# A change to a kernel

A Trainium2 kernel in raw Bass. Each change is traced through the code before it is run; then its result is given, and at the end why.

## The inputs

From the reference program:

~~~python
kernel_name = 'mk_seq_postln_d1_jaxref_r4_fa05a4'
~~~

The reference program's inputs, by name, type and shape:

~~~text
L0_attn_x: float32 [8, 1024, 256]
L0_attn_Wq: float32 [256, 256]
L0_attn_bq: float32 [256]
L0_attn_Wk: float32 [256, 256]
L0_attn_bk: float32 [256]
L0_attn_Wv: float32 [256, 256]
L0_attn_bv: float32 [256]
L0_attn_Wo: float32 [256, 256]
L0_attn_bo: float32 [256]
L0_ffn_router_w0: float32 [256, 32]
L0_ffn_wg0: float32 [32, 256, 128]
L0_ffn_wu0: float32 [32, 256, 128]
L0_ffn_wd0: float32 [32, 128, 256]
L0_ffn_router_w1: float32 [256, 32]
L0_ffn_wg1: float32 [32, 256, 128]
L0_ffn_wu1: float32 [32, 256, 128]
L0_ffn_wd1: float32 [32, 128, 256]
~~~

## The kernel

This version passes the check below. Parts that the changes do not touch are left out, as marked.

~~~python
import numpy as np
import math
import concourse.bass as bass
from concourse import mybir
from contextlib import ExitStack
F32, BF16, I32, U32 = mybir.dt.float32, mybir.dt.bfloat16, mybir.dt.int32, mybir.dt.uint32
F32R = mybir.dt.float32r
ALU, ACT, AX = mybir.AluOpType, mybir.ActivationFunctionType, mybir.AxisListType
P = 128
L, D, H, DH = 1024, 256, 16, 16
DC = D // P
G = 4
HALF = 512
KC = L // P
UPB = H // G
STEPS = (L // HALF) * KC
SPB = UPB * STEPS
LEAD = STEPS + 6
# ... lines 19 to 33 left out
NE, HID, NG, TOPK = 32, 128, 2, 2
# ... lines 35 to 42 left out
    at, out = 0, {}
# ... lines 44 to 54 left out
    return run
def schedule(nb):
    b_jobs, a_jobs = {}, {}
    put = lambda jobs, t, *job: jobs.setdefault(t, []).append(job)
    for b in range(nb):
# ... lines 60 to 66 stand in the diff
        for i in range(KC):
            put(b_jobs, start - 7 + i, "V", b, i)
        if b == nb - 1:
            continue
        at = chain_at(nb, b)
        for i in range(KC):
            put(a_jobs, at["O"] + i, "O", b, i)
        for i in range(KC // 2):
            put(b_jobs, at["T"] + i // at["rate"], "T", b, i)
            put(a_jobs, at["L"] + i // at["rate"], "L", b, i)
        put(a_jobs, at["R"], "R", b)
    put(a_jobs, chain_at(nb, nb - 2)["E"], "E")
    return b_jobs, a_jobs
# ... lines 80 to 87 stand in the diff
                  rank_sums=50, choices=52, table=53, E=55)
        rate = 2
    return dict({name: end + t for name, t in at.items()}, rate=rate)
def list_at(nb, b, t):
# ... lines 92 to 98 stand in the diff
NSET = 5
SPILL = 3 * P
LISTS = NG * TOPK
QUARTERS = 4
QUARTER = L // QUARTERS
HEADS, LONE_HEADS = (0, 2, 1, 3), (0, 1, 2, 3)
MAX_STEPS, NORM_STEPS, TOP_STEPS, ROUTE_STEPS, RANK_STEPS = 2, 2 * KC + 13, 2 * KC * NG + 2, 8, 11
# ... lines 106 to 113 stand in the diff
AHEAD = 8
NGU, HT_LAG, DOWN_LAG = 3, 2, 3
TWO_Y = OWNER_AT[1] + 4
def home(nb):
    return nb * L - 2 * P
# ... lines 119 to 124 left out
def program(nc, nb, dram, cols, width):
    b_jobs, a_jobs = schedule(nb)
    n_steps = SPB * nb
    first = min(b_jobs)
    steps_end = n_steps + PV_LAG
    n_units = UPB * nb
    n_blank = NG * NE // BLANK
    heads_of = lambda t: HEADS if t + LEAD < n_steps else LONE_HEADS
# ... lines 133 to 138 left out
    for t in range(first, steps_end):
        if 0 <= t < n_steps:
# ... lines 141 to 143 left out
        for job in b_jobs.get(t, []):
            b_no[job] = nb_all
            nb_all += 1
        if 0 <= t + LEAD < n_steps:
            a_no[("A", t + LEAD)] = na_all
            na_all += 2
        for job in a_jobs.get(t, []):
            a_no[job] = na_all
            na_all += 1
        if t + LEAD == n_steps - 1:
            b_lone, a_lone = nb_all, na_all
    with ExitStack() as ctx:
        ps = lambda name, shape: ctx.enter_context(nc.psum_tensor(name, shape, F32))
        sem = lambda name: ctx.enter_context(nc.semaphore(name))
        class Region:
            def __init__(self, at, end):
                self.at, self.end = at, end
            def tensor(self, name, shape, dt=F32):
                t = nc.alloc_sbuf_tensor_at(name + "_sb", shape, dt, offset=self.at)
                self.at += -(-math.prod(shape[1:]) * (2 if dt == BF16 else 4) // 32) * 32
                assert self.at <= self.end, (name, self.at, self.end)
                return t
        kept = Region(SBUF_FROM, SBUF_TO)
        sb = kept.tensor
# ... lines 168 to 178 left out
        WGU, WD, WE = NE * DC * 2 * HID, D, NE // WCHUNK
# ... lines 180 to 183 left out
        sb = w0.tensor
        x_t = sb("x_t", [P, DC, L])
        w_q, w_k, w_v = (sb(n, [P, DC, D]) for n in ("w_q", "w_k", "w_v"))
# ... lines 187 to 193 left out
        w_o = sb("w_o", [P, DC, D])
# ... lines 195 to 200 left out
        sb = w1.tensor
# ... lines 202 to 205 left out
        y = sb("y", [P, KC, D])
# ... lines 207 to 226 left out
        sb = attn.tensor
# ... lines 228 to 232 left out
        bo_row = sb("bo_row", [P, D])
# ... lines 234 to 240 left out
        x1_of = lambda b: x1_cols(parts[0][:, :, :].rearrange("p n l -> p (n l)") if b < nb - 2 else v_sb[b % 2][:, 0:KC * D])
        first_k_swapped = y[:, 0:L // D, :].rearrange("p t d -> p (t d)")
# ... lines 243 to 271 left out
        s_pool, s_mask = sem("pool_step"), sem("upper_parts_made")
# ... lines 273 to 287 left out
        con = lambda name: consts[:, cols[name][0]:cols[name][0] + cols[name][1]]
        pool_no = {}
        k_step = lambda b, c: SPB * b + (-48, -16)[c]
        pool_order = []
        for b in range(nb):
            for c in range(DC):
# ... lines 294 to 300 stand in the diff
                    pool_order.append((list_at(nb, b, t)[0], "list", (b, t)))
        pool_order.sort(key=lambda x: x[0])
        count = 0
        for _, name, args in pool_order:
            pool_no[(name, args)] = count
            count += {"split": SPLIT_STEPS if args != (0, 0) else 0, "bias_y": 1, "norm_o": 2 * DC, "choose": 0, "rank_sums": 0, "list": 0}[name]
        norm_o_done = lambda b: pool_no[("norm_o", (b,))] + 2 * DC
        split_done = lambda n: pool_no[("split", divmod(n, DC))] + SPLIT_STEPS
        def wait_split(eng, n):
            if n == 0:
                eng.wait_ge(s_low, 2)
            else:
                eng.wait_ge(s_pool, split_done(n))
        listed_before = lambda b, t: 16 * (LISTS * (b * KC // 2 + (t // 2 if b < nb - 2 else 0)) + (TOPK * (t // 2) if b == nb - 2 else 0))
# ... lines 315 to 321 left out
        def rotate(eng, b, c, which):
            at = pool_no[("split", (b, c))] + 3 * which
# ... lines 324 to 327 left out
            eng.tensor_tensor(f[:, :], f[:, :], trig[:, 0, :], ALU.mult).then_inc(s_pool, 1)
            eng.tensor_tensor(swapped, swapped, trig[:, 1, :], ALU.mult).then_inc(s_pool, 1)
            eng.wait_ge(s_pool, at + 2)
            eng.tensor_tensor(f[:, :], f[:, :], swapped, ALU.add).then_inc(s_pool, 1)
        def lower(eng, b, c, which):
# ... lines 333 to 338 left out
            eng.tensor_tensor(parts[which][:, 1, :], feat[which][:, :], parts[which][:, 0, :],
                              ALU.subtract).then_inc(s_pool, 1)
        def upper(vec, b, c, which):
            n = b * DC + c
            vec.wait_ge(s_pool, pool_no[("split", (b, c))] + 3 * (which + 1))
# ... lines 344 to 368 left out
        def norm_o(eng, b):
            at = pool_no[("norm_o", (b,))]
            eng.wait_ge(s_oraw, 16 * (G + 1) * UPB * (b + 1))
            eng.wait_ge(s_den, 16 * (2 + H) * (b + 1))
            for c in range(DC):
                o = o_feat[b % 2][:, c, :]
                eng.tensor_tensor(o, o, o_den[:, c, :], ALU.mult).then_inc(s_pool, 1)
                eng.wait_ge(s_pool, at + 2 * c + 1)
                eng.tensor_scalar(o, o, bias[:, 2, c:c + 1], None, ALU.add).then_inc(s_pool, 1)
        def choose(pool, b):
# ... lines 379 to 392 left out
        def rank_sums(pool, b):
            at = RANK_STEPS * b
            get = lambda x: x.rearrange("p (g e t) -> p g e t", g=NG, t=KC)
# ... lines 396 to 400 left out
            pool.tensor_tensor(get(totals[:, :]), get(totals[:, :]),
                              keep["counts"][:, b, :, :].unsqueeze(3).to_broadcast([P, NG, NE, KC]), ALU.add).then_inc(s_rank, 1)
            pool.wait_ge(s_rank, at + 4)
            pool.tensor_tensor(keep["counts"][:, b + 1, :, :], keep["counts"][:, b, :, :],
                              get(incl[:, :])[:, :, :, KC - 1], ALU.add).then_inc(s_rank, 1)
            pool.wait_ge(s_rank, at + 5)
            pool.tensor_tensor(rr, rr, get(totals[:, :]).rearrange("p g e t -> p g t e"), ALU.add).then_inc(s_rank, 1)
# ... lines 408 to 411 left out
        def o_out(eng, u):
            b, g = divmod(u, UPB)
            eng.wait_ge(s_ocp, 2 * (u + 1))
            if g == 0 and b >= 2:
                eng.wait_ge(s_afill, a_no[("O", b - 2, KC - 1)] + 1)
# ... lines 417 to 422 left out
        def spread_inverse(eng, b, heads):
            if b:
                eng.wait_ge(s_pool, norm_o_done(b - 1))
# ... lines 426 to 443 left out
        def attention_sync(sp):
# ... lines 445 to 451 left out
            def swap(b, c, which):
                sp.wait_ge(s_bdrain, b_no[("QK"[which], b, c, QUARTERS - 1)] + 1)
                if which == 1:
                    sp.wait_ge(s_pool, pool_no[("split", (b, c))] + 3)
# ... lines 456 to 467 left out
            def parts_out(b, c, which):
# ... lines 469 to 471 left out
                else:
                    sp.wait_ge(s_pool, pool_no[("split", (b, c))] + 7 + which)
# ... lines 474 to 512 left out
            def den_out(b):
# ... lines 514 to 529 left out
            def residual(b):
                if b:
                    sp.wait_ge(s_x1, 16 * b)
                    sp.wait_ge(s_bfill, b_no[("T", b - 1, KC // 2 - 1)] + 1)
# ... lines 534 to 536 left out
            def x1_out(b):
                sp.wait_ge(s_scaled, KC * (b + 1))
                sp.dma_start(dram["x1"][b * L:(b + 1) * L, :].rearrange("(t p) d -> p t d", p=P),
                             y[:, :, :]).then_inc(s_x1, 16)
            def stage_in(b, t):
# ... lines 542 to 545 left out
                sp.dma_start(stage[t % 2][:, :, 0:D], dram["x1"][m * P:(m + 1) * P, :].unsqueeze(1).to_broadcast([P, TOPK, D])
                             ).then_inc(s_stage[t % 2], 16)
            def first_gate_up(c):
                sp.wait_ge(s_bfill, b_no[("V", nb - 1, KC - 1)] + 1)
                sp.wait_ge(s_pool, split_done(nb * DC - 1))
# ... lines 551 to 554 left out
            def first_down(c):
                if c < 4:
                    sp.wait_ge(s_bfill, b_no[("S", STEPS * (n_units - 1) - 1, heads_of(STEPS * (n_units - 1) - 1)[-1])] + 1)
                elif c < 6:
                    sp.wait_ge(s_afill, a_no[("O", nb - 2, KC - 1)] + 1)
# ... lines 560 to 565 left out
            turns = []
            for i in range(n_blank):
                turns.append(((i + 1) * (n_steps - 8) / (n_blank + 1) + 0.5, 9, blank, (i,)))
            for b in range(nb):
                for c in range(DC):
                    t = k_step(b, c)
                    if (b, c) == (0, 0):
                        turns.append((t + 1, 0, first_swap, ()))
                    else:
                        turns.append((t + 1, 0, swap, (b, c, 0)))
                        turns.append((t + 3, 0, swap, (b, c, 1)))
                    turns.append((t + 13, 0, parts_out, (b, c, 0)))
                    turns.append((t + 14, 0, parts_out, (b, c, 1)))
                    for g in (2 * c, 2 * c + 1):
                        u = UPB * b + g
                        if u:
                            turns.append((max(t + 15, STEPS * (u - 2) + 1), 1, stack, (u,)))
                        else:
                            turns.append((t + 12, 0, first_stack, ()))
# ... lines 585 to 591 stand in the diff
                        at, rate = list_at(nb, b, t)
                        turns.append((at - 1.5 * LISTS / rate, 7, stage_in, (b, t)))
            for u in range(n_units):
                turns.append((STEPS * u - 3, 2, max_row, (u,)))
                if u + 1 < n_units:
                    turns.append((STEPS * (u + 1) + 2, 3, o_out, (sp, u)))
            start = SPB * (nb - 1)
            for c, at in enumerate((5, 8, 11, 14, 17, 20, 33, 35)):
                turns.append((start + at, 8, first_gate_up, (c,)))
            for c, at in ((4, 37), (5, 38), (6, 46), (7, 47), (0, 49), (1, 50), (2, 51), (3, 52)):
                turns.append((start + at, 8, first_down, (c,)))
            turns.append((n_steps - 0.5, 9, first_rows, ()))
            turns.sort(key=lambda x: (x[0], x[1]))
            for _, _, transfer, args in turns:
                transfer(*args)
        def attention_gpsimd(pool):
            for i in range(NSTK):
                for n, lo in enumerate((SIDE // 2, SIDE + SIDE // 2)):
# ... lines 610 to 620 left out
            for _, name, args in pool_order:
                if name == "split" and args == (0, 0):
                    wait_split(pool, 0)
                elif name == "split":
# ... lines 625 to 628 left out
                elif name == "bias_y":
                    b, = args
                    pool.wait_ge(s_y, 16 * (b + 1))
                    pool.tensor_tensor(y[:, :, :], y[:, :, :], bo_row[:, :].unsqueeze(1).to_broadcast([P, KC, D]),
                                       ALU.add).then_inc(s_pool, 1)
                elif name == "norm_o":
                    norm_o(pool, *args)
                elif name == "choose":
                    choose(pool, *args)
                elif name == "rank_sums":
                    rank_sums(pool, *args)
                elif name == "list":
# ... lines 641 to 647 left out
                    pool.tensor_copy(rows[:, :, D:ROW].bitcast(I32), keep["place"][:, :, m:m + 1]).then_inc(s_marked, 1)
                    pool.wait_ge(s_marked, m + 1)
                    step, rate = list_at(nb, b, t)
                    for n, (g, kk) in enumerate((g, kk) for g in range(NG if b < nb - 2 else 1) for kk in range(TOPK)):
                        pool.wait_ge(s_pv, min(step - 1 + n // rate, n_steps))
                        scatter_rows(pool, rows[:, kk, :], g, kk, listed[:, kk, g, at:at + 1], dram).then_inc(s_list[t % 2], 16)
        def attention_scalar(act):
# ... lines 655 to 669 left out
            def values(b, i):
                src = arrived()
                if b >= 2:
                    act.wait_ge(s_pv, SPB * (b - 1))
                act.activation(v_sb[b % 2][:, i * H * VW:(i + 1) * H * VW].rearrange("p (h d) -> p h d", d=VW)[:, :, 0:DH],
                               src[:, 0:D].rearrange("p (h d) -> p h d", d=DH), ACT.Copy).then_inc(s_bdrain, 1)
            def columns(b, i):
# ... lines 677 to 679 left out
                else:
                    act.wait_ge(s_pv, SPB * (b + 1))
# ... lines 682 to 691 left out
            for t in range(first, steps_end):
                if t == k_step(0, 0) + 1:
                    first_stack()
                for k in range(2):
                    if 0 <= t < n_steps:
                        for j in heads_of(t)[2 * k:2 * k + 2]:
# ... lines 698 to 700 left out
                            act.activation(probs[t % NPR][:, j, :], src[:, :], ACT.Exp,
                                           scale=float(DH) ** -0.5).then_inc(s_bdrain, 1)
                    n = t - PV_LAG
                    if k == 0 and 0 <= n < n_steps and n % KC == KC - 1:
# ... lines 705 to 709 left out
                for name, *args in b_jobs.get(t, []):
                    if name in ("Q", "K"):
                        features("QK".index(name), *args)
                    elif name == "V":
                        values(*args)
                    elif name == "T":
# ... lines 716 to 718 left out
                for b in range(nb - 1):
                    at = chain_at(nb, b)
                    i, n = t - at["scale"], 1 if at["rate"] == 1 else 4
                    if 0 <= i < KC // n:
                        act.wait_ge(s_norm, NORM_STEPS * (b + 1))
                        for a in range(n * i, n * i + n):
                            act.activation(y[:, a, :], y[:, a, :], ACT.Identity, bias=shift[:, a:a + 1],
                                           scale=rstd[:, a:a + 1]).then_inc(s_scaled, 1)
# ... lines 727 to 729 left out
        def attention_tensor(pe):
# ... lines 731 to 785 left out
            def project_out(b, i):
                out = a_tile()
                pe.wait_ge(s_pool, norm_o_done(b))
                for c in range(DC):
                    ins = pe.matmul(out[:, 0, 0:D], o_feat[b % 2][:, c, i * P:(i + 1) * P], w_o[:, c, :],
                                    start=c == 0, stop=c == DC - 1)
                ins.then_inc(s_afill, 1)
            def route(b, i):
                out = a_tile()
                pe.wait_ge(s_bdrain, b_no[("T", b, i)] + 1)
                for a in range(2):
                    for dc in range(DC):
                        ins = pe.matmul(out[:, 0, a * NG * NE:(a + 1) * NG * NE], x1_of(b)[:, 2 * i + a, dc, :], router[:, dc, :],
                                        start=dc == 0, stop=dc == DC - 1)
                ins.then_inc(s_afill, 1)
            def count(b):
                out = a_tile()
                pe.wait_ge(s_route, ROUTE_STEPS * (b + 1))
                for half, lhs in enumerate((ones_bf, tri_bf)):
# ... lines 805 to 835 left out
            def pv(t, lo, hi):
# ... lines 837 to 839 left out
                if lo == 0:
                    pe.wait_ge(s_bdrain, b_no[("S", t, heads_of(t)[-1])] + 1)
                    if t % SPB == 0:
# ... lines 843 to 852 left out
            for t in range(first, steps_end):
                if t == 0:
                    pe.wait_ge(s_set, NSET)
                ta = t + LEAD
                in_a, in_b = 0 <= ta < n_steps, 0 <= t < n_steps
                for k in range(2):
# ... lines 859 to 864 left out
                    if 0 <= t - PV_LAG < n_steps:
                        if in_a and 0 < (t - PV_LAG) % KC < KC - 1 and not b_jobs.get(t) and not a_jobs.get(t):
                            pv(t - PV_LAG, k * HALF // 2, (k + 1) * HALF // 2)
                        elif k == 0:
                            pv(t - PV_LAG, 0, HALF)
                for name, *args in b_jobs.get(t, []):
                    if name in ("Q", "K"):
                        features("QK".index(name), *args)
                    elif name == "V":
                        values(*args)
                    elif name == "T":
# ... lines 876 to 878 left out
                if k_step(0, 0) <= t < k_step(0, 0) + UNREAD or (-LEAD <= t < 0 and t not in b_jobs):
                    unread()
                for name, *args in a_jobs.get(t, []):
                    if name == "O":
                        project_out(*args)
                    elif name == "L":
                        route(*args)
                    elif name == "R":
# ... lines 887 to 889 left out
        def attention_vector(vec):
# ... lines 891 to 895 left out
            def add_heads(b, i):
                src = arrived()
                vec.wait_ge(s_pool, pool_no[("bias_y", (b,))] + 1)
                vec.tensor_tensor(y[:, i, :], src[:, 0, 0:D], y[:, i, :], ALU.add).then_inc(s_adrain, 1)
# ... lines 900 to 912 left out
            def split_max(u):
# ... lines 914 to 916 left out
                vec.tensor_scalar(max_parts[:, :, 0, :].bitcast(I32), maxima[u % 2][:, :, :].bitcast(I32), TOP12, None,
                                  ALU.bitwise_and).then_inc(s_max, 1)
                vec.wait_ge(s_max, MAX_STEPS * u + 1)
                vec.tensor_tensor(max_parts[:, :, 1, :], maxima[u % 2][:, :, :], max_parts[:, :, 0, :],
                                  ALU.subtract).then_inc(s_max, 1)
# ... lines 922 to 928 stand in the diff
                yield 6
            def norm(b):
                at = NORM_STEPS * b
# ... lines 932 to 938 stand in the diff
                    yield 1
                vec.wait_ge(s_norm, at + 2 * KC)
                yield from inverse_root(vec, s_norm, at + 2 * KC, mean_var[:, :, 1], rstd, half_var, newton)
                vec.wait_ge(s_norm, at + 2 * KC + 12)
                vec.scalar_tensor_tensor(shift[:, :], mean_var[:, :, 0], -1.0, rstd[:, :], ALU.mult, ALU.mult).then_inc(s_norm, 1)
                yield 1
            def top2(b):
                n = KC * NG
                at = TOP_STEPS * b
                vec.wait_ge(s_adrain, a_no[("L", b, KC // 2 - 1)] + 1)
                for i in range(n):
                    vec.max(top_val[:, i, :], logits[:, i, :]).then_inc(s_top, 1)
                    yield 1
                vec.wait_ge(s_top, at + n)
                for i in range(n):
                    vec.max_index(top_idx[:, i, :], top_val[:, i, :], logits[:, i, :]).then_inc(s_top, 1)
                    yield 1
                vec.tensor_tensor(shifted[:, 0:n * NE].rearrange("p (a e) -> p a e", e=NE), logits[:, :, :],
                                  top_val[:, :, 0:1].to_broadcast([P, n, NE]), ALU.subtract).then_inc(s_top, 1)
                yield 6
                vec.tensor_tensor(shifted[:, n * NE:], top_val[:, :, 1], top_val[:, :, 0], ALU.subtract).then_inc(s_top, 1)
                yield 1
            def route(b):
                n = KC * NG
                at = ROUTE_STEPS * b
                vec.wait_ge(s_eexp, b + 1)
                vec.tensor_reduce(denom[:, :], exps[:, 0:n * NE].rearrange("p (a e) -> p a e", e=NE), AX.X, ALU.add).then_inc(s_route, 1)
                yield 6
                vec.wait_ge(s_route, at + 1)
                vec.reciprocal(denom[:, :], denom[:, :]).then_inc(s_route, 1)
                yield 1
            def marks(b):
# ... lines 971 to 978 left out
            def ranks(b):
                at = RANK_STEPS * b
                vec.wait_ge(s_rank, at + 1)
                vec.wait_ge(s_adrain, a_no[("R", b)] + 1)
                vec.tensor_tensor_scan(incl[:, :], scan_bf[:, :], totals[:, :], 0.0, ALU.mult, ALU.add).then_inc(s_rank, 1)
                yield 6
            def early_table():
                vec.wait_ge(s_rank, RANK_STEPS * (nb - 1))
                for _ in owner_table(vec, 0, True):
                    yield 1
            def ranks_of_choices(b):
# ... lines 990 to 999 left out
                if b >= 2:
                    for i in range(2):
                        vec.wait_ge(s_list[i], 16 * LISTS * KC // 2 * (b - 1))
                vec.scalar_tensor_tensor(listed[:, :, :, half], keep["expert"][:, :, :, half], float(region(nb)),
                                         keep["rank"][:, :, :, half], ALU.mult, ALU.add).then_inc(s_rank, 1)
                yield 1
            chores = [(STEPS * u - 6, 0, split_max(u)) for u in range(n_units)]
# ... lines 1007 to 1022 stand in the diff
                        break
                    chore = min(ready, key=lambda x: (x[1] != 0, x[0]))
                    cost = next(chore[2], None)
                    if cost is None:
                        chores.remove(chore)
                    else:
                        room -= cost
# ... lines 1030 to 1039 left out
            for t in range(first, steps_end):
                ta = t + LEAD
                if 0 <= ta < n_steps:
                    u, i = divmod(ta, STEPS)
                    if i == 0 and u >= 2:
                        vec.wait_ge(s_max, MAX_STEPS * (u - 1))
                    for k in range(2):
# ... lines 1047 to 1053 stand in the diff
                    elif name == "L":
                        take_logits(*args)
                    elif name == "R":
# ... lines 1057 to 1062 stand in the diff
        x_rows += [sb(f"x_rows{i}", [P, ROW]) for i in range(2, NXG)]
        x_cols = [sb(f"x_cols{i}", [P, DC, P]) for i in range(NXT)]
# ... lines 1065 to 1071 stand in the diff
        spare = sb("spare", [P, 2, NG, P])
        owner_row = [sb(f"owner_row{g}", [4, P], I32) for g in range(NG)]
# ... lines 1074 to 1079 stand in the diff
        down_at = lambda g: (WE if g == 0 else 0) * WD
        acc = w_gu[0][:, :].rearrange("p (t d) -> p t d", d=D)
        pair_of = lambda x: x.rearrange("p (k d) -> p k d", k=TOPK)
        ring = [b[:, :, 0:D] for b in back[0:NBK]] + [pair_of(w_d[:, (NE * WD + i * TOPK * D):(NE * WD + (i + 1) * TOPK * D)]) for i in range(2)]
        at_end = [pair_of(w_gu[1][:, i * TOPK * D:(i + 1) * TOPK * D]) for i in range(KC)]
        cut_room = Region(w1_at, w1_at + 16 * L)
# ... lines 1086 to 1088 left out
        def table_room(room, S, halves):
            return dict(whole=room("whole", [P, S], I32), bounds=room("bounds", [P, NE + S]), ones=room("table_ones", [P, S]),
                        width=room("width", [P, S]), ends=room("ends", [P, S]), off=room("off", [P, S]),
                        below=room("below", [P, halves, S]), picked=room("picked", [P, halves, S]),
                        **{name: room("table_" + name, [P, halves, NE]) for name in ("mine", "part")},
                        **{name: room("table_" + name, [P, halves]) for name in ("ids", "seg", "base", "first", "held", "moved")})
# ... lines 1095 to 1101 left out
        def owner_table(vec, g, early):
# ... lines 1103 to 1107 left out
            ids, seg, base, first, held, moved = (k[x][:, :] for x in ("ids", "seg", "base", "first", "held", "moved"))
# ... lines 1109 to 1168 left out
            if not early:
                step(vec.tensor_tensor(part, mine, each(keep["counts"][:, nb, g, :], NE), ALU.mult))
                yield
                step(vec.tensor_reduce(held, part, AX.X, ALU.add))
# ... lines 1173 to 1177 left out
                step(vec.tensor_tensor(held, first, held, ALU.min))
                yield
                step(vec.scalar_tensor_tensor(moved, held, float(region(nb)), moved, ALU.is_gt, ALU.mult))
                yield
                step(vec.tensor_tensor(again_of[g][:, :], first, held, ALU.subtract))
                yield
                step(vec.tensor_tensor(first, held, moved, ALU.add))
# ... lines 1185 to 1194 left out
        for job, slot in ([(("O", i), O_AT + i) for i in range(KC)] + [(("T", i), T_AT + i) for i in range(KC // 2)]
                          + [(("L", i), L_AT + i) for i in range(KC // 2)] + [(("R", i), R_AT + i) for i in range(2)]
# ... lines 1197 to 1200 left out
        assert OWNER_AT[0] + 2 < EARLY - NXG
        uses = []
        for t in range(TT):
            b, i = divmod(t, KC)
            uses.append((NT + FIRST_AT + 2 * t, 0, t))
            uses.append((NT + n_covered(b) + LAST_AT + (2 if b < nb - 2 else 1) * i, 1, t))
        uses.sort()
        use_no = {(which, t): n for n, (_, which, t) in enumerate(uses)}
        assert all(use_no[0, t] < use_no[1, t] for t in range(TT))
        in_ring = [n for n, (_, which, t) in enumerate(uses) if not (which and t >= TT - KC)]
        place_of = {n: i for i, n in enumerate(in_ring)}
# ... lines 1212 to 1221 left out
        s_x = [sem(f"x_rows_in{i}") for i in range(NXG)]
# ... lines 1223 to 1225 left out
        s_placed = [sem(f"y_placed{i}") for i in range(NY)]
        s_again, s_remarked = [sem(f"stage_again{i}") for i in range(2 * NBK)], sem("stage_remarked")
        s_listed = [sem(f"stage_listed{i}") for i in range(2 * NBK)]
# ... lines 1229 to 1237 left out
        def attention_over(eng):
            eng.wait_ge(s_pv, n_steps)
# ... lines 1240 to 1250 left out
        def placed(eng, n):
            eng.wait_ge(s_placed[n % NY], 16 * (n // NY + 1))
# ... lines 1253 to 1272 left out
        def load_rows(sp, n):
# ... lines 1274 to 1279 left out
            elif n == 2:
                attention_over(sp)
            elif n == EARLY:
                all_listed(sp, 2 * KC)
            elif n == NT:
                all_listed(sp, 3 * KC)
            if n >= NXG:
                sp.wait_ge(s_tx, n - NXG + 1)
                sp.wait_ge(s_spot, n - NXG + 1)
            row, _, at, col = owner_at(n)
            at = sp.value_load(row[at:at + 1, col:col + 1], min_val=0, max_val=list_rows(nb) - P)
            sp.dma_start(x_rows[n % NXG][:, :], dram["rows"][g][bass.ds(at, P), :]).then_inc(s_x[n % NXG], 16)
        def finish_sync(sp):
            def load_stage(m):
# ... lines 1294 to 1297 left out
                sp.dma_start(back[i][:, :, 0:D], dram["x1"][n * P:(n + 1) * P, :].unsqueeze(1).to_broadcast([P, TOPK, D])
                             ).then_inc(s_again[i], 16)
            def chain():
# ... lines 1301 to 1313 left out
                sp.dma_start(dram["x1"][b * L:(b + 1) * L, :].rearrange("(t p) d -> p t d", p=P),
# ... lines 1315 to 1324 left out
            def weights():
                for i, c in enumerate((0, 1, 4, 5, 6, 7, 2, 3)):
# ... lines 1327 to 1330 left out
                    if c == 2:
                        all_listed(sp, 3 * KC - NBK)
# ... lines 1333 to 1338 left out
            def combined():
                for n, (slot, which, t) in enumerate(uses):
# ... lines 1341 to 1351 left out
                    if n in place_of:
# ... lines 1353 to 1355 left out
                        if which == 0:
                            sp.dma_start(acc[:, t, :], dram["x1"][t * P:(t + 1) * P, :]).then_inc(s_use[r], 16)
# ... lines 1358 to 1375 left out
        def finish_gpsimd(pool):
            def place_y(n):
                pool.wait_ge(s_yr, n + 1)
                pool.indirect_dma_start(dram["y"][n // NT],
                                        bass.IndirectOffsetOnAxis(ap=spot[n % NSP][:, :], axis=0),
                                        y_rows[n % NY][:, :], None).then_inc(s_placed[n % NY], 16)
            def mark(m):
# ... lines 1383 to 1385 left out
                pool.tensor_copy(back[i][:, :, D:ROW].bitcast(I32), keep["place"][:, :, n:n + 1]).then_inc(s_remarked, 1)
# ... lines 1387 to 1390 left out
            def listing():
# ... lines 1392 to 1402 left out
                for m in range(KC, 2 * KC):
                    yield LIST_AT[0] + 2 * (m - KC)
                    if m == KC:
                        pool.wait_ge(s_rank, RANK_STEPS * (nb - 1) + LAST_RANK_STEPS)
                    scatter(m, 0)
# ... lines 1408 to 1416 stand in the diff
                place_y(n)
                run(n)
        def finish_scalar(act):
            b = nb - 1
            def columns(n):
# ... lines 1422 to 1424 left out
                if n - NXT + 1 > 0:
                    act.wait_ge(s_gu, n - NXT + 1)
                act.activation(x_cols[n % NXT][:, :, :], ps_x[n % 2][:, 0:DC, :], ACT.Copy).then_inc(s_xc, 1)
            def silu(n):
                act.wait_ge(s_gu, n + 1)
                if n >= NGU:
                    act.wait_ge(s_hid, n - NGU + 1)
# ... lines 1432 to 1437 stand in the diff
            def drains():
                for i in range(KC // 2):
                    yield T_AT + i + 1
                    act.wait_ge(s_cfill, c_no[("T", i)] + 1)
                    act.activation(x1_of(b)[:, 2 * i:2 * i + 2, :, :], ps_id[:, :].rearrange("p (a b c) -> p a b c", a=2, b=DC),
                                   ACT.Copy).then_inc(s_cdrain, 1)
            def chain():
# ... lines 1445 to 1447 left out
                for i in range(2):
                    yield SCALE_AT + i
                    act.wait_ge(s_norm, NORM_STEPS * nb)
                    for a in range(4 * i, 4 * i + 4):
                        act.activation(y[:, a, :], y[:, a, :], ACT.Identity, bias=shift[:, a:a + 1],
                                       scale=rstd[:, a:a + 1]).then_inc(s_scaled, 1)
# ... lines 1454 to 1456 left out
            def finish():
                for b in range(nb):
                    for i in range(KC):
# ... lines 1460 to 1463 left out
                        act.activation(acc[:, t, :], acc[:, t, :], ACT.Identity, bias=shift2[:, b % 2, i:i + 1],
                                       scale=rstd2[:, b % 2, i:i + 1]).then_inc(s_fin, 1)
# ... lines 1466 to 1486 left out
        def finish_tensor(pe):
            b = nb - 1
            def transpose_x(n):
                if n == 0:
                    attention_over(pe)
                pe.wait_ge(s_x[n % NXG], 16 * (n // NXG + 1))
                if n - 1 > 0:
                    pe.wait_ge(s_xc, n - 1)
                for dc in range(DC):
                    ins = pe.transpose(ps_x[n % 2][:, dc, :], x_rows[n % NXG][:, dc * P:(dc + 1) * P], con("ident"))
                ins.then_inc(s_tx, 1)
            def gate_up(n, e):
# ... lines 1499 to 1501 left out
                elif g == 1 and i < NE and i % WE == 0:
# ... lines 1503 to 1506 left out
                for dc in range(DC):
                    ins = pe.matmul(ps_g[n % NGU][:, 0:2 * HID], x_cols[n % NXT][:, dc, :],
# ... lines 1509 to 1516 left out
            def down(n, e):
# ... lines 1518 to 1520 left out
                elif g == 1 and i < NE and i % WE == 0:
# ... lines 1522 to 1525 left out
                elif n > 0:
                    pe.wait_ge(s_yr, n if n <= TWO_Y else n - 1)
                pe.matmul(y_bank(n)[:, 0:D], hidden_t[n % 2][:, :], w_d[:, bass.ds(e * D + down_at(g), D)],
                          start=True, stop=True).then_inc(s_down, 1)
            def project_out(i):
                pe.wait_ge(s_norm2, 2 * DC)
                for c in range(DC):
                    ins = pe.matmul(ps_id[:, 0:D], o_feat[b % 2][:, c, i * P:(i + 1) * P], w_o[:, c, :],
# ... lines 1534 to 1542 left out
            def route(i):
                for a in range(2):
                    for dc in range(DC):
                        ins = pe.matmul(ps_id[:, a * NG * NE:(a + 1) * NG * NE], x1_of(b)[:, 2 * i + a, dc, :], router[:, dc, :],
                                        start=dc == 0, stop=dc == DC - 1)
                ins.then_inc(s_cfill, 1)
# ... lines 1549 to 1562 left out
            def chain(n):
# ... lines 1564 to 1566 left out
                if name == "O":
# ... lines 1568 to 1578 left out
            def load_expert(n):
                owners_known(pe, n)
                row, at, _, col = owner_at(n)
# ... lines 1582 to 1599 left out
        def finish_vector(vec):
# ... lines 1601 to 1606 left out
            def drains():
                for i in range(KC):
                    yield O_AT + i + 1
                    drained("O", i)
                    if i == 0:
                        vec.wait_ge(s_pool, pool_no[("bias_y", (b,))] + 1)
                    vec.tensor_tensor(y[:, i, :], ps_id[:, 0:D], y[:, i, :], ALU.add).then_inc(s_cdrain, 1)
# ... lines 1614 to 1619 left out
                drained("R", 0)
# ... lines 1621 to 1623 left out
                drained("R", 1)
# ... lines 1625 to 1635 left out
            def chain():
# ... lines 1637 to 1650 left out
                for i in range(KC):
                    yield O_AT + i + 1
                    vec.wait_ge(s_cdrain, c_no["O", i] + 1)
# ... lines 1654 to 1697 left out
                get = lambda x: x.rearrange("p (g e t) -> p g e t", g=NG, t=KC)
# ... lines 1699 to 1702 left out
                vec.wait_ge(s_cdrain, c_no["R", 0] + 1)
# ... lines 1704 to 1711 left out
                vec.tensor_tensor(keep["counts"][:, nb, :, :], keep["counts"][:, b, :, :],
                                  get(incl[:, :])[:, :, :, KC - 1], ALU.add).then_inc(s_rank, 1)
                yield R_AT + 3
                vec.wait_ge(s_cdrain, c_no["R", 1] + 1)
                vec.wait_ge(s_rank, at + 4)
                vec.tensor_tensor(rr, rr, get(totals[:, :]).rearrange("p g e t -> p g t e"), ALU.add).then_inc(s_rank, 1)
# ... lines 1718 to 1773 left out
            def tile_work(n):
                if n < N:
# ... lines 1776 to 1782 left out
                    if n < EARLY:
                        vec.tensor_copy(spot[n % NSP][:, :], place).then_inc(s_spot, 1)
# ... lines 1785 to 1845 left out
        def _(sp):
# ... lines 1847 to 1849 left out
        def _(pool):
# ... lines 1851 to 1853 left out
        def _(act):
# ... lines 1855 to 1857 left out
        def _(pe):
# ... lines 1859 to 1861 left out
        def _(vec):
# ... lines 1863 to 1922 left out
def build(nc, nb, a):
# ... lines 1924 to 1926 left out
    dram["parts"] = nc.dram_tensor("parts_dram", [nb * DC, 2, NPART, P, L], F32, kind="Internal").ap()
    dram["den"] = nc.dram_tensor("den_dram", [nb, H, L], F32, kind="Internal").ap()
    dram["inv"] = nc.dram_tensor("inv_dram", [nb, H, L], F32, kind="Internal").ap()
    dram["x1"] = nc.dram_tensor("x1_dram", [tokens, D], F32, kind="Internal").ap()
    dram["rows"] = [nc.dram_tensor(f"rows_dram{g}", [list_rows(nb), ROW], F32, kind="Internal").ap() for g in range(NG)]
    dram["y"] = [nc.dram_tensor(f"y_dram{g}", [tokens * TOPK + n_tiles(tokens) * P, D], F32, kind="Internal").ap() for g in range(NG)]
# ... lines 1933 to 1937 left out
    nb = arrays["x"].shape[0]
# ... lines 1939 to 1944 left out
~~~

## The check

Each version is built for the chip and then run in the instruction-level simulator with its race detector on. The run must end, and the outputs must be finite and agree with the reference within bounds. A version can fail by a data race, a semaphore race, a deadlock, NaN or inf, wrong values, a read of memory that it has not written, or a refusal by the build. The simulator fills memory that was never written with NaN and refuses most reads of bytes that still belong to an earlier tile. The race detector takes semaphore waits and drains, with what follows from them, as order. Queue order serves between TensorE's matmuls and transposes, except in the row-tile case below; on another engine it does not order a compute instruction's write after an earlier compute instruction's read, whatever the distance. It also counts as data races, when nothing orders them, two engines on one PSUM bank and 32-partition quadrant, reads included; two matmuls from different row tiles of one tiling mode into one bank and quadrant; and two Pool instructions in which different Q7 cores both read or both write the same 16 partitions, the cores being counted from each operand's start partition. A wait on an engine's compute instruction covers its earlier compute instructions. Most reads of SBUF or PSUM bytes last written under another tensor's name are refused, padding included.

## Change 1, to the kernel above

~~~diff
--- before.py
+++ after.py
@@ -60,7 +60,7 @@
         start, end = SPB * b, SPB * (b + 1)
         for u in range(UPB):
             put(b_jobs, start + STEPS * u - 4, "M", UPB * b + u)
-        for c, at in enumerate((start - 56, start - 24 if b else start - 21)):
+        for c, at in enumerate((start - 56, start - 33 if b else start - 21)):
             for q in range(QUARTERS):
                 put(b_jobs, at + q, "Q", b, c, q)
                 put(b_jobs, at + QUARTERS + q, "K", b, c, q)
@@ -80,8 +80,8 @@
 def chain_at(nb, b):
     end = SPB * (b + 1)
     if b < nb - 2:
-        at = dict(O=22, norm=23, scale=38, T=48, L=50, x1=48, top2=55, exp=67, route=68, choose=69, marks=72, R=75, ranks=76,
-                  rank_sums=77, choices=81)
+        at = dict(O=22, norm=23, scale=39, T=48, L=50, x1=48, top2=57, exp=67, route=73, choose=74, marks=75, R=78, ranks=79,
+                  rank_sums=80, choices=86)
         rate = 1
     else:
         at = dict(O=22, norm=23, scale=38, T=40, L=41, x1=40, top2=43, exp=45, route=46, choose=46, marks=47, R=48, ranks=49,
@@ -92,7 +92,7 @@
     if b < nb - 3:
         return SPB * (b + 2) + (27 if t < KC - 2 else 38) + LISTS * t, 1
     if b == nb - 3:
-        return SPB * (b + 2) + 23 + LISTS * t // 2, 2
+        return SPB * (b + 2) + 26 + LISTS * t // 2, 2
     return SPB * (b + 1) + 54 + t, 2
 BLANK = 4
 ROW = D + 1
@@ -106,8 +106,8 @@
 SPLIT_STEPS = 8
 SPILL_STEPS = 5
 LAST_RANK_STEPS = 13
-NXG, NXT, NY, NBK = 8, 3, 6, 4
-NSP = 2 * NY
+NXG, NXT, NY, NBK = 8, 3, 8, 4
+NSP = 12
 DEN_AT, NORM_AT, O_AT, SCALE_AT, T_AT, L_AT, TOP_AT, R_AT = 2, 10, 15, 26, 27, 31, 36, 44
 OWNER_AT, LIST_AT, MARK_AT, STAGE_AT, W1_AT = (58, 68), (51, 84), 41, 33, 84
 FIRST_AT, LAST_AT, ADD_LAG = 9, 7, 4
@@ -294,7 +294,7 @@
                 pool_order.append((k_step(b, c), "split", (b, c)))
             pool_order.append((SPB * b + (57 if b < nb - 1 else SPB), "bias_y", (b,)))
             if b < nb - 1:
-                pool_order.append((SPB * (b + 1) + 8, "norm_o", (b,)))
+                pool_order.append((SPB * (b + 1) + 11, "norm_o", (b,)))
                 pool_order.append((chain_at(nb, b)["choose"], "choose", (b,)))
                 pool_order.append((chain_at(nb, b)["rank_sums"], "rank_sums", (b,)))
                 for t in range(KC):
@@ -585,7 +585,7 @@
                 turns.append((SPB * b + 54, 4, residual, (b,)))
                 if b + 1 < nb:
                     turns.append((SPB * (b + 1) + 3, 4, den_in, (b,)))
-                    turns.append((SPB * (b + 1) + 6, 4, den_out, (b,)))
+                    turns.append((SPB * (b + 1) + 9, 4, den_out, (b,)))
                     turns.append((chain_at(nb, b)["x1"], 5, x1_out, (b,)))
                     turns.append((SPB * b + 3, 6, next_x, (b + 1,)))
                     for t in range(KC):
@@ -922,7 +922,7 @@
                 yield 2
             def split_upper(b, c, which):
                 upper(vec, b, c, which)
-                yield 0
+                yield 4
             def recip(b):
                 vec.wait_ge(s_den, 16 * ((2 + H) * b + 1))
                 vec.reciprocal(den[:, :], den[:, :]).then_inc(s_recip, 1)
@@ -932,7 +932,7 @@
                 for i in range(KC):
                     vec.wait_ge(s_adrain, a_no[("O", b, i)] + 1)
                     vec.bn_stats(stats[:, i, :], y[:, i, :]).then_inc(s_norm, 1)
-                    yield 4
+                    yield 5
                 vec.wait_ge(s_norm, at + KC)
                 for i in range(KC):
                     vec.bn_aggr(mean_var[:, i, :], stats[:, i, :]).then_inc(s_norm, 1)
@@ -1007,16 +1007,24 @@
             for b in range(nb):
                 for c in range(DC):
                     if b or c:
-                        at = k_step(b, c) + (8 if b else 10)
+                        at = k_step(b, c) + (8 + c if b else 10)
                         chores += [(at, 0, split_upper(b, c, 0)), (at + 3, 0, split_upper(b, c, 1))]
                 end = SPB * (b + 1)
                 if b < nb - 1:
                     at = chain_at(nb, b)
-                    chores += [(end + 5, 1, recip(b)), (at["norm"], 2, norm(b)), (at["top2"], 3, top2(b)), (at["route"], 4, route(b)),
+                    chores += [(end + 8, 1, recip(b)), (at["norm"], 2, norm(b)), (at["top2"], 3, top2(b)), (at["route"], 4, route(b)),
                                (at["marks"], 4, marks(b)), (at["ranks"], 5, ranks(b)), (at["choices"], 6, ranks_of_choices(b))]
             chores.append((chain_at(nb, nb - 2)["table"], 7, early_table()))
             def between(t):
-                room = 4 if 0 <= t + LEAD < n_steps else 1 << 30
+                held = [name for name, *_ in b_jobs.get(t, []) + a_jobs.get(t, [])]
+                if t + LEAD >= n_steps:
+                    room = 1 << 30
+                elif t >= SPB * (nb - 1):
+                    room = 4
+                elif "O" in held:
+                    room = 5
+                else:
+                    room = 7 if any(name in held for name in "QKV") else 0
                 while True:
                     ready = [x for x in chores if x[0] <= t and (room > 0 or x[1] == 0)]
                     if not ready:
@@ -1047,7 +1055,6 @@
                         src = arrived()
                         vec.tensor_reduce(maxima[u % 2][:, 1 - k, i:i + 1], src[:, :, :].rearrange("p a q -> p (a q)"), AX.X,
                                           ALU.max).then_inc(s_adrain, 1)
-                between(t)
                 for name, *args in a_jobs.get(t, []):
                     if name == "O":
                         add_heads(*args)
@@ -1057,6 +1064,7 @@
                         take_counts(*args)
                     else:
                         take_early()
+                between(t)
             assert not [x for x in chores if next(x[2], None) is not None]
         tiles = Region(tiles_at, SBUF_TO)
         sb = tiles.tensor
@@ -1065,7 +1073,7 @@
         gate = [sb(f"gate{i}", [P, HID]) for i in range(NGU)]
         hidden = [sb(f"hidden{i}", [P, HID]) for i in range(NGU)]
         hidden_t = [sb(f"hidden_t{i}", [P, P]) for i in range(2)]
-        y_rows = [sb(f"y_rows{i}", [P, D]) for i in range(NY)]
+        y_rows = [sb(f"y_rows{i}", [P, D]) for i in range(NY - 2)]
         back = [sb(f"back{i}", [P, TOPK, ROW]) for i in range(NBK)]
         more = Region(o_feat_at, o_feat_at + 16 * L)
         back += [more.tensor(f"back{i}", [P, TOPK, ROW]) for i in range(NBK, 2 * NBK)]
@@ -1074,6 +1082,7 @@
         spot = [sb(f"spot{i}", [P, 1], I32) for i in range(NSP)]
         stats2, mean_var2 = sb("stats2", [P, 2, KC, 6]), sb("mean_var2", [P, 2, KC, 2])
         rstd2, half_var2, newton2, shift2 = (sb(n, [P, 2, KC]) for n in ("rstd2", "half_var2", "newton2", "shift2"))
+        y_rows += [sb(f"y_rows{i}", [P, D]) for i in range(NY - 2, NY)]
         weights0, weights1 = Region(w0_at, w1_at), Region(w1_at, t_at)
         w_gu = [weights0.tensor("w_gu0", [P, WGU]), weights1.tensor("w_gu1", [P, WGU])]
         w_d = weights0.tensor("w_d", [P, (NE + WE) * WD])
@@ -1408,9 +1417,9 @@
                     yield LIST_AT[0] + 2 * (m - KC) + 1
                     scatter(m, 1)
                 for m in range(2 * KC, 3 * KC):
-                    yield LIST_AT[1] + 4 * (m - 2 * KC)
+                    yield LIST_AT[1] + 8 * (m - 2 * KC)
                     scatter(m, 0)
-                    yield LIST_AT[1] + 4 * (m - 2 * KC) + 2
+                    yield LIST_AT[1] + 8 * (m - 2 * KC) + 4
                     scatter(m, 1)
             run = paced(listing())
             for n in range(N):
@@ -1432,6 +1441,8 @@
                 act.activation(gate[n % NGU][:, :], ps_g[n % NGU][:, 0:HID], ACT.Silu).then_inc(s_silu, 1)
             def rows_out(m):
                 act.wait_ge(s_down, m + 1)
+                if m == NY - 2:
+                    act.wait_ge(s_pool, pool_no[("bias_y", (b,))] + 1)
                 if m >= NY:
                     placed(act, m - NY)
                 act.activation(y_rows[m % NY][:, :], y_bank(m)[:, 0:D], ACT.Copy).then_inc(s_yr, 1)
~~~

### Trace

Step 1, the hunks in order.
- schedule: Q/K of feature chunk 1 moves from start-24 to start-33 for b>0.
- chain_at: for b < nb-2, scale, top2, exp, route, choose, marks, R, ranks, rank_sums and choices move later.
- list_at: block nb-3 moves from +23 to +26.
- NY goes 6 to 8, touching y_rows and s_placed. NSP stays 12 in value.
- norm_o moves +8 to +11 and den_out +6 to +9.
- split_upper costs 4 and bn_stats costs 5. Chunk 1's split_upper starts one later, recip at end+8.
- between(t) gets a step-dependent room and moves behind the a_jobs.
- y_rows[6..7] are allocated after shift2 in tiles.
- Pool's last eight listings are spaced 8 instead of 4.
- rows_out waits for bias_y at m == 6.

Step 2, Q/K timing. STEPS=16, SPB=64, LEAD=22. Chunk 0 runs at start-56..-49, chunk 1 now at start-33..-26, V at start-7..0. The first swap turn for chunk 1 is k_step+1 = start-15, behind K's end, with `sp.wait_ge(s_bdrain, b_no[...] + 1)`. b_no is recomputed from the schedule, so the counts follow. Could features(b,1) overwrite feat while chunk 0 is still read? Chunk 0's lower pieces leave at start-48+14 = start-34, one step ahead of start-33. The wait inside features is left out; the printed turns put the producer first, so no circular order appears.

Step 3, norm in an ordinary block. Room: O steps (22..29 of a period) give 5, Q/K/V steps give 7 (8..15, 31..38, 57..63 and 0), others 0. Norm starts at 23. In block 0 each O step from 23 on runs one bn_stats, t=24 and 27 also take split_upper (4, leaving 1, so bn_stats still runs); in later blocks choices, which start at 22, go first. Split_max at 26 (2, leaving 3) drops none. The remaining statistics and 21 small units fall at 31..35. Act scales at 39 with `act.wait_ge(s_norm, NORM_STEPS * (b + 1))`, so the producer is earlier.

Step 4, top2 and counts. L runs at 50..53 and top2 at 57, after it. Top2 costs 16+16+6+1 = 39. Steps 57..63 offer 49, less 8 for split_upper and a few for split_max; it ends by step 64 and exp is at 67. Route at 73 costs 6+1.

Does moving between behind the a_jobs close a cycle at R? Vec's take_counts at 78 waits for PE's count, which waits `s_route, ROUTE_STEPS * (b + 1)`. The marks chore must therefore end by between(77). It has 75, 76 and 77 with room 7, enough for at least three operations of cost 6. The body of marks is left out; its eight lines leave place for about two such operations.

t=8 takes recip, t=9 the reduce, t=10 split_max and the reciprocal, t=11 a first marks operation, t=12 and 13 two more, since a cost may overshoot. That again holds about three operations before R at 14. It fits, without much margin.

Step 6, choices of block nb-3 now start at 22 of the last block, norm(nb-2) at 23. The chore with the earlier start goes first, so does norm miss its scale at 38? Without choices, eight bn_stats end near 31 and 21 units at 4 per step end near 37. RANK_STEPS is 11, and the printed ones account for most of them outside ranks_of_choices. With two large operations and the listed one, choices hold 22, 23 and part of 24, and norm ends at about 38. Act then waits inside its step 38. Vec reaches between(38) on PE work of step 38, which does not need that scale. Four large operations would push the end to about 40, where Act's stalled drains could stop PE before Vec gets there. Lines 990 to 999 are left out, so this stays a risk and not a finding.

Step 7, block nb-2's own chain. From rel 42, `t + LEAD >= n_steps` makes room unlimited. L at 41..42, top2 at 43, marks at 47, R at 48, table at 53, E at 55: each chore finishes in an earlier step than the a_job that needs it, even with between last.

Step 8, den_out, recip and norm_o. den_in at +3, recip at +8, den_out at +9, norm_o at +11, O at +22. All keep producer before consumer. Pool's pool_no is built from the sorted list, so its s_pool values follow.

Step 9, NY=8. place_y(n) reads y_rows[n % 8] and increments s_placed[n % 8]. Act rewrites at m>=8 after `placed(act, m - NY)`, which expects 16*((m-8)//8+1), the full count. Only one DMA per semaphore is in flight. Did spot depend on 2*NY? It was 12 and is 12; placed(n) computes its slot with the new NY for any caller. The guard at spot's reuse is left out.

Step 10, y_rows[6..7]. They are 1 KiB each, [P, 256] fp32, at the end of tiles. The other tiles keep their addresses. The new bytes presumably cover bo_row, last read by Pool's bias_y(nb-1). The first write is m=6, behind `act.wait_ge(s_pool, pool_no[("bias_y", (b,))] + 1)`, and m=7 follows on Act. That bias_y waits only on s_y from the residual transfer, issued in attention, so no cycle through place_y arises. Act writes the rows before place_y reads them under the same name. The size is 2 KiB; the region's end is not printed, so its total cannot be formed.

Step 11, listing. The last scatter is at 84+56+4 = 144 instead of 114. load_rows(NT) waits all_listed(3*KC), so tile 144 must come before NT. The passing 114 already demanded a large NT; eight blocks would give about 128+31 = 159. nb is not printed. Weight chunk 2 waits for 20 pieces, now at slot 112 instead of 98; its slot is left out. There are no stage loads for m=16..23: these scatters read the buffers staged for m=8..15 again, so no stage load hangs on the slower spacing.

Step 12, weighing. No printed line gives a certain fault. The real danger is a deadlock, from choices against norm in the last block or from the slower listing. The riskiest new access is y_rows[6] over attention data, closed by the bias_y wait in rows_out. The forecast is a pass, with deadlock as the alternative.

Verdict before the run: it passes the check (chance of passing: 66 in 100).

### Result

The version passed the check. It also gave the right result on a Trainium2 chip.

## Why change 1 passed

A near version failed with a data race:

~~~text
RaceCondition: Single-core race (core 0)
WRITE(y_rows6_sb_168) without proper synchronization with prior op READ(bo_row_sb_113) which is Pool instruction #505, but this WRITE is only synchronized with Pool instructions through #502.
Prior Instruction I-8684 :  PL TensorTensor wait:S[y_in]>=128 out=[dt.float32@y_sb_78_set:[[2048, 128], [1, 2048]]] in=[dt.float32@y_sb_78_set:[[2048, 128], [1, 2048]], dt.float32@bo_row_sb_113_set:[[256, 128], [0, 8], [1, 256]]] op=AluOpType.add  update:S[pool_step]++1
[cut]
~~~

From that version to this one:

~~~diff
--- before.py
+++ after.py
@@ -1442,4 +1442,6 @@
             def rows_out(m):
                 act.wait_ge(s_down, m + 1)
+                if m == NY - 2:
+                    act.wait_ge(s_pool, pool_no[("bias_y", (b,))] + 1)
                 if m >= NY:
                     placed(act, m - NY)
~~~

`y_rows += [sb(f"y_rows{i}", [P, D]) for i in range(NY - 2, NY)]` puts y_rows6 on bytes that the message shows were read as bo_row. The last such read is Pool's `bias_y` of the last block: `wait:S[y_in]>=128` equals `16 * (b + 1)` at b = 7, so nb is 8.

The near version lacked `act.wait_ge(s_pool, pool_no[("bias_y", (b,))] + 1)`. Its write to y_rows6 was ordered only behind Pool instructions through #502, while the read of bo_row was #505. The write is likely the activation in `rows_out`, since the message names no writer. Before it stood `act.wait_ge(s_down, m + 1)`, and `placed(act, m - NY)` begins only at m = 8, so neither covered that read.

The added wait sits at m == NY - 2 = 6, before the first write to y_rows6. It asks for the increment that the `bias_y` add itself carries; by the check's text a wait on a compute instruction also covers Pool's earlier compute instructions. y_rows7 follows at m = 7 on the same engine, behind the same wait. No cycle arises: `bias_y` waits on `s_y` and is issued in `attention_gpsimd`, before any `place_y`. The deciding rule is that a read on one engine and an overwrite on another need an order between them, by a semaphore wait or what follows from waits and drains: the message shows that it was missing, and the architecture page states that the engines synchronize only through semaphores.

The trace in hindsight. The forecast was right. Step 10 decided it: it found the shared bytes, the last reader and the wait at m = 6. Its "presumably cover bo_row" was a guess, since not all allocation lines are printed; the near run's message confirms it.

One detail is false: step 1 lists exp among the values of `chain_at` that move later, but the diff keeps `exp=67`. Step 4 uses 67, so the forecast does not rest on the slip.

Steps 4 and 5 guessed the length of `marks`, step 6 that of `ranks_of_choices`, and step 11 guessed eight blocks and an NT near 159. The message gives nb = 8. The pass settles the feared deadlocks, choices against norm and the slower listing to slot 84 + 56 + 4 = 144, as well as the space for the 2 KiB and the unseen guard on `spot`. How much slack the pacing leaves stays unknown. The chip's right result is separate evidence.

To carry over. When a buffer ring grows into bytes that an earlier phase used, find the last reader of those bytes on every engine, and check that the first write to each new slot is ordered behind that reader by a semaphore wait or a drain, or by what follows from them; the ring's reuse wait starts too late for this.
